# A change to a kernel

A Trainium2 kernel in Tile for eight cores. Each change is traced through the code before it is run; then its result is given, and at the end why.

## The inputs

From the reference program:

~~~python
kernel_name = 'mk_conv_preact_d2_conv_nchw384_a4d7be'
~~~

The reference program's inputs, by name, type and shape, before any split over the cores:

~~~text
x: bfloat16 [2, 384, 256, 256]
L0_conv_fft_filter: bfloat16 [384, 8, 5]
L0_conv_w_in: bfloat16 [384, 384]
L0_conv_w_dw: bfloat16 [384, 1, 3, 3]
L0_conv_w_out: bfloat16 [384, 192]
L1_conv_alpha_detail: bfloat16 [1, 384, 1, 1]
~~~

## The kernel

This version passes the check below. Parts that the changes do not touch are left out, as marked.

~~~python
from collections import deque
import numpy as np
import ml_dtypes
from concourse import mybir
import concourse.bass as bass
from concourse.libnrt import fabric_of, logical_to_physical_core_id, PhysicalAddress
from concourse.kernels.custom_comms.mesh import tile_mesh_alltoall_device, tile_mesh_allgather_device
BF = mybir.dt.bfloat16
FP = mybir.dt.float32
ACT = mybir.ActivationFunctionType
ALU = mybir.AluOpType
AX = mybir.AxisListType
GR = [list(range(8))]
CH = 578
GD = 36
NCH = 4 * CH
# ... lines 17 to 39 left out
def _tables():
# ... lines 41 to 49 left out
    selc = np.zeros((64, 64, 128), np.float32)
# ... lines 51 to 55 left out
    pm = np.zeros((128, 2), np.float32)
# ... lines 57 to 59 left out
    seld = np.zeros((9, 128, 128), np.float32)
    selh = np.zeros((18, 128, 128), np.float32)
    for ro in range(8):
        for co in range(16):
            o = _px(ro, co)
            for dy in (-1, 0, 1):
                for dx in (-1, 0, 1):
# ... lines 67 to 71 left out
                    if r == -1 and 0 <= c < 16:
                        h, st = c, 16
                    elif r == 8 and 0 <= c < 16:
                        h, st = 32 + c, 16
                    elif c == -1 and 0 <= r < 8:
                        h, st = 64 + r, 8
                    elif c == 16 and 0 <= r < 8:
                        h, st = 80 + r, 8
                    else:
                        h, st = {(-1, -1): 96, (-1, 16): 98, (8, -1): 100, (8, 16): 102}[(r, c)], 1
                    selh[tap, o, h] = 1
                    selh[9 + tap, o, h + st] = 1
    t["seld"] = seld
    t["selh"] = selh
# ... lines 86 to 115 left out
    for i, (n, m) in enumerate(cfg):
# ... lines 117 to 121 left out
    gm = np.zeros((128, 3, 32), np.float32)
    gmt = np.zeros((32, 3, 128), np.float32)
    for b in range(3):
        for p in range(128):
            gm[p, b, (b * 128 + p) // 12] = 1.0 / 96
            gmt[(b * 128 + p) // 12, b, p] = 1
    t["gm"], t["gmt"] = gm, gmt
    return t
def kernel(tc, ins, outs):
    nc = tc.nc
    x, out = ins["x"], outs[0]
    filt, w_in = ins["L0_conv_fft_filter"], ins["L0_conv_w_in"]
    w_dw, w_out = ins["L0_conv_w_dw"], ins["L0_conv_w_out"]
    alpha = ins["L1_conv_alpha_detail"]
    pid = nc.partition_id()
# ... lines 137 to 139 left out
    d_pm = nc.inline_tensor(tb["pm"], "t_pm")
    d_b64 = nc.inline_tensor(tb["b64"], "t_b64")
    d_selc = nc.inline_tensor(bf(tb["selc"]), "t_selc")
    d_seld = nc.inline_tensor(bf(tb["seld"]), "t_seld")
    d_selh = nc.inline_tensor(bf(tb["selh"]), "t_selh")
    d_am = nc.inline_tensor(tb["amain"], "t_am")
    d_ah = nc.inline_tensor(tb["ahalo"], "t_ah")
    d_kcs = nc.inline_tensor(bf(tb["kcs"]), "t_kcs")
    d_khs = nc.inline_tensor(bf(tb["khs"]), "t_khs")
    d_eps = nc.inline_tensor(np.broadcast_to(tb["eps"][:, None, :], (8, 128, 1)).astype(np.float32), "t_eps")
    d_gm = nc.inline_tensor(tb["gm"], "t_gm")
    d_gmt = nc.inline_tensor(tb["gmt"], "t_gmt")
# ... lines 152 to 158 left out
    G_d = [[nc.dram_tensor(f"G_d{b}{h}", [128, 8, 768], BF) for h in range(2)] for b in range(2)]
    X_d = [[nc.dram_tensor(f"X_d{b}{h}", [128, 8, 1536], BF) for h in range(2)] for b in range(2)]
    dma = nc.sync.dma_start
    evn = [0]
    def evict(o, i, w=None):
        evn[0] += 1
        if (evn[0] & 1 if w is None else w):
# ... lines 166 to 172 stand in the diff
            return pp.tile([128, 2, 1024], BF, name="psb", tag="ps")
        ident = cst.tile([128, 128], BF, name="ident")
        ones = cst.tile([128, 128], FP, name="ones")
        epst = cst.tile([128, 1], FP, name="epst")
        sc1 = [cst.tile([128, 3, 2], FP, name=f"sc1_{b}") for b in range(2)]
        Xn = [cst.tile([128, 2 * GX + G4], BF, name=f"Xn{i}") for i in range(2)]
        H2 = [cst.tile([115, G4], BF, name=f"H2{i}") for i in range(2)]
        KM = [cst.tile([128, 384], BF, name=f"KM{i}") for i in range(2)]
        KH = [cst.tile([115, 384], BF, name=f"KH{i}") for i in range(2)]
        am = cst.tile([128, 128], FP, name="am")
        ah = cst.tile([115, 128], FP, name="ah")
        hot = cst.tile([115, 128], FP, name="hot")
        idf = cst.tile([128, 128], FP, name="idf")
        epsd = cst.tile([128, 1], FP, name="epsd")
        alb = cst.tile([4, 12], BF, name="alb")
# ... lines 188 to 203 stand in the diff
                    for j in range(self.nj):
                        nc.vector.bn_stats(out=self.st[:, k, q * self.nj + j, :], in_=t[:, k, j * 512:(j + 1) * 512])
            def gather(self):
                pool, st = self.pool, self.st
                mv = pool.tile([128, 3, 2], FP, name="mv", tag="mv", bufs=1)
                for k in range(3):
                    nc.vector.bn_aggr(out=mv[:, k, :], in_=st[:, k])
                sq = pool.tile([128, 3, 1], FP, name="sq", tag="sq", bufs=1)
                nc.vector.tensor_tensor(sq[:], mv[:, :, 0:1], mv[:, :, 0:1], ALU.mult)
                nc.vector.tensor_tensor(mv[:, :, 1:2], mv[:, :, 1:2], sq[:], ALU.add)
                self.every = pool.tile([128, 8, 6], FP, name="every", tag="every", bufs=1)
                tile_mesh_allgather_device(tc, self.every[:], mv[:].rearrange("p a b -> p (a b)"), "R p f -> S p R f", replica_groups=GR, stream="a")
            def finish(self):
                pool = self.pool
                tot = pool.tile([128, 6], FP, name="tot", tag="tot", bufs=1)
                nc.vector.tensor_reduce(tot[:], self.every[:].rearrange("p r f -> p f r"), AX.X, ALU.add)
                pt = ps()
                for k in range(3):
                    nc.tensor.matmul(pt[0:32, 0, 0:2], lhsT=gm[:, k, :], rhs=tot[:, 2 * k:2 * k + 2], start=(k == 0), stop=(k == 2))
                gs_ = pool.tile([32, 2], FP, name="gs_", tag="gs_", bufs=1)
                nc.vector.tensor_copy(gs_[:], pt[0:32, 0, 0:2])
                g2 = pool.tile([32, 2], FP, name="g2", tag="g2", bufs=1)
                nc.vector.tensor_tensor(g2[:, 0:1], gs_[:, 0:1], gs_[:, 0:1], ALU.mult)
                nc.vector.tensor_tensor(g2[:, 0:1], gs_[:, 1:2], g2[:, 0:1], ALU.subtract)
                nc.scalar.activation(g2[:, 1:2], g2[:, 0:1], ACT.Sqrt, bias=epst[0:32, :])
                nc.vector.reciprocal(gs_[:, 1:2], g2[:, 1:2])
                pt = ps()
                for k in range(3):
                    nc.tensor.matmul(pt[:, 0, 2 * k:2 * k + 2], lhsT=gmt[:, k, :], rhs=gs_[:], start=True, stop=True)
                nc.vector.tensor_copy(sc1[self.b][:].rearrange("p a b -> p (a b)"), pt[:, 0, 0:6])
        class L1:
            def __init__(self, lp, kp, nland):
                self.lp = lp
                self.xb = deque((Xn[i], H2[i]) for i in range(2))
                self.xi = {}
                self.look = 1
                self.done = 0
                self.land = [kp.tile([128, 7, 1024], BF, name=f"land{i}") for i in range(nland)]
                self.nl = 0
# ... lines 243 to 260 stand in the diff
                nc.vector.tensor_tensor(sq[:, 0:1], mv[:, 0:1], mv[:, 0:1], ALU.mult)
                nc.vector.tensor_tensor(mv[:, 1:2], mv[:, 1:2], sq[:, 0:1], ALU.add)
                pt = ps()
                nc.tensor.matmul(pt[:, 0, 0:2], lhsT=ones[:], rhs=mv[:], start=True, stop=True)
                nc.vector.tensor_copy(mv[:], pt[:, 0, 0:2])
                nc.vector.tensor_tensor(sq[:, 0:1], mv[:, 0:1], mv[:, 0:1], ALU.mult)
                nc.vector.tensor_tensor(sq[:, 0:1], mv[:, 1:2], sq[:, 0:1], ALU.subtract)
                nc.scalar.activation(sq[:, 1:2], sq[:, 0:1], ACT.Sqrt, bias=epst[:])
                nc.vector.reciprocal(sq[:, 2:3], sq[:, 1:2])
                nc.vector.tensor_scalar(sq[:, 3:4], sq[:, 1:2], -1.0, None, ALU.add)
                nc.vector.scalar_tensor_tensor(KM[n][:, 0:128], idf[:], sq[:, 3:4], am[:], ALU.mult, ALU.add)
                nc.vector.scalar_tensor_tensor(KH[n][:, 0:128], hot[:], mv[0:115, 0:1], ah[:], ALU.mult, ALU.add)
                self.grp[g] += [mv, sq]
            def norm(self, i):
                g, e = divmod(i, 3)
                Xc, mv, sq = self.grp[g]
                X, H = self.xi[i] = self.xb.popleft()
                xv = X[:, GX:GX + G4].rearrange("p (r c f) -> p r c f", c=4, f=32)
                for hf in range(2):
                    nc.vector.tensor_scalar(xv[:, 0:16, :, hf * 16:hf * 16 + 16], Xc[:, hf, :, e].rearrange("p r (c f) -> p r c f", c=4),
                                            mv[:, 0:1], sq[:, 2:3], ALU.subtract, ALU.mult)
                for h0, h1, src, sh in ((0, 32, X[96:128], -1), (32, 33, X[127:128], -129), (33, 34, X[112:113], 127),
                                        (64, 96, X[0:32], 1), (96, 97, X[15:16], -127), (97, 98, X[0:1], 129),
# ... lines 284 to 289 stand in the diff
            def outs(self):
# ... lines 291 to 297 stand in the diff
                bufs = self.xi.pop(i)
                self.xb.append(bufs)
# ... lines 300 to 306 stand in the diff
                        nc.tensor.matmul(pt[:, u, 0:384], lhsT=Hh[:, pc + u, :], rhs=KH[n][:], start=False, stop=True)
                    sq = lp.tile([128, 2, 256], BF, name="sqr", tag="sqr")
# ... lines 309 to 324 stand in the diff
                            rank = arm.logical % 8
                            if rank == 0:
                                cc.wait_entry_barrier(synchronizes=[ld[:]])
                                cc.wait_inc(cc.sems[0], INC_TOTAL, acquire=[ld[:]])
                                continue
                            l0 = arm.logical - rank
                            dphys = logical_to_physical_core_id(l0, arm.node_id_4)
                            pa0 = PhysicalAddress.from_phys(dphys, node_id=arm.node_id_4) if isinstance(dphys, int) else dphys
                            mask = fab.reachable_engines(arm.pa.rid, arm.pa.pnc // 2, pa0.rid, pa0.pnc // 2)
# ... lines 334 to 340 stand in the diff
                nc.gpsimd.memset(X[:], 0.0)
                nc.gpsimd.memset(H[:], 1.0)
# ... lines 343 to 367 stand in the diff
            Wm = wp.tile([128, 48, 128], BF, name="Wm")
            WH = wp.tile([128, 48, 128], BF, name="WH")
            WE = wp.tile([128, 48, 96], BF, name="WE")
            gm = wp.tile([128, 3, 32], FP, name="gm")
            gmt = wp.tile([32, 3, 128], FP, name="gmt")
# ... lines 373 to 383 stand in the diff
                dma2(out=ident[:], in_=d_id[:])
                for h in range(2):
                    sl = slice(24 * h, 24 * h + 24)
                    ch = bass.ds(pid * 24 + 192 * h, 24)
                    dma2(out=nat[sl, 0:40], in_=filt[ch, :, :].rearrange("a k l -> a (k l)"))
                    dma2(out=nat[sl, 96:105], in_=w_dw[ch, :, :, :].rearrange("a o k l -> a (o k l)"))
                    dma2(out=nat[sl, 64 + 9 * h:73 + 9 * h], in_=w_dw[ch, :, :, :].rearrange("a o k l -> a (o k l)"))
                b64 = pr.tile([40, 64], FP, name="b64")
                dma2(out=b64[:], in_=d_b64[:])
                selt = pr.tile([128, 128, 128], BF, name="selt")
                selc, selh, seld = selt[0:64, 0:64], selt[64:82], selt[96:105]
# ... lines 395 to 408 stand in the diff
                wtap = pr.tile([128, 48], BF, name="wtap")
                w18, w9 = wtap[64:82], wtap[96:105]
                nc.scalar.copy(FT[:], pb[0:40, 0, 0:48])
                nc.scalar.copy(w18, pb[64:82, 0, 0:48])
                nc.scalar.copy(w9, pb[96:105, 0, 0:48])
                pt = ps()
                nc.tensor.matmul(pt[0:64, 0, 0:48], lhsT=b64[:], rhs=FT[:], start=True, stop=True)
                hh = pr.tile([64, 48], BF, name="hh")
                nc.scalar.copy(hh[:], pt[0:64, 0, 0:48])
                wo2 = pr.tile([128, 3, 2, 96], BF, name="wo2")
                for k in range(3):
                    nc.scalar.copy(wo2[:, k].rearrange("p c (r i) -> p c r i", i=12), wo[:, k, :].rearrange("p (r c i) -> p c r i", c=2, i=12))
                for k in range(3):
                    pb = ps(BF)
                    for j in range(3):
                        nc.tensor.transpose(pb[:, 0, j * 128:(j + 1) * 128], wn[:, j, k * 128:(k + 1) * 128], ident[:])
                    wv = winT[:, k, :].rearrange("p (s a i) -> p s a i", a=2, i=4)
                    for a in range(2):
                        nc.scalar.copy(wv[:, :, a, :], pb[:, 0, a * 192:(a + 1) * 192].rearrange("p (s i) -> p s i", i=4))
                for k in range(3):
                    pb = ps(BF)
                    for cc in range(2):
                        nc.tensor.transpose(pb[0:96, 0, cc * 128:(cc + 1) * 128], wo2[:, k, cc, :], ident[:])
# ... lines 432 to 444 stand in the diff
                        nc.tensor.matmul(pt[:, q // 8, (q % 8) * 48:(q % 8) * 48 + 48], lhsT=selc[:, g * 16 + q, :], rhs=hh[:], start=True, stop=True)
                    for k in range(2):
                        for r2 in range(2):
# ... lines 448 to 457 stand in the diff
                    nc.gpsimd.tensor_copy(WE[:, cs, 16 * h:16 * h + 16], Csb[:, cs, 112:128])
                    nc.gpsimd.tensor_copy(WE[:, cs, 32 + 16 * h:48 + 16 * h], Csb[:, cs, 0:16])
                    nc.gpsimd.tensor_copy(WE[:, cs, 64 + 8 * h:72 + 8 * h], Csb[:, cs, 15:128:16])
                    nc.gpsimd.tensor_copy(WE[:, cs, 80 + 8 * h:88 + 8 * h], Csb[:, cs, 0:128:16])
                for g in range(6):
                    pt = ps()
                    for q in range(8):
                        j = g * 8 + q
                        nc.tensor.matmul(pt[:, q // 4, (q % 4) * 128:(q % 4) * 128 + 128], lhsT=Csb[:, j, :], rhs=Dsb[:, j, :], start=True, stop=True)
                    nc.scalar.copy(Wm[:, g * 8:(g + 1) * 8, :].rearrange("p (a c) o -> p a (c o)", a=2), pt[:])
                for q in range(8):
# ... lines 469 to 522 stand in the diff
                        dma(out=T[:, hf].rearrange("p r a f -> p r (a f)"), in_=T_d[self.b][hf][:, :, s * 256:(s + 1) * 256])
                    return T
# ... lines 525 to 530 stand in the diff
                        ov = Eb[0:96, GD + i * CH:GD + (i + 1) * CH].rearrange("p (c f) -> p c f", f=34)[:, 0:16, 0:32].rearrange("p c (h f) -> p h c f", h=2)
                        iv = pt[0:96, 0, :].rearrange("p (h c f) -> p h c f", h=2, c=16)
                        if i % 2:
                            nc.vector.tensor_copy(ov, iv)
                        else:
                            nc.scalar.copy(ov, iv)
# ... lines 537 to 543 stand in the diff
                    for i in range(4):
                        pt = ps()
                        hv = Hv[:, i, 0:16, 0:32].rearrange("p c (h f) -> p h c f", h=2)
                        for ab in range(2):
                            j = ab * 24 + s * 4 + i
                            nc.tensor.matmul(pt[:, ab, :], lhsT=Wm[:, j, :], rhs=T[:, :, :, ab * 4 + i, :], start=True, stop=False)
                            nc.tensor.matmul(pt[:, ab, :], lhsT=WH[:, j, :], rhs=hv, start=False, stop=True)
                        ga = lp.tile([128, 512], BF, name="ga", tag="ga")
                        nc.scalar.activation(ga[:], pt[:, 0, :], ACT.Gelu)
                        ci = (s % 3) * 4 + i
# ... lines 554 to 589 stand in the diff
                            nc.vector.tensor_copy(gc[:, k * 2:k * 2 + 2].rearrange("p u a c -> p u (a c)"),
# ... lines 591 to 601 stand in the diff
                                for blk in range(3):
                                    nc.tensor.matmul(pt[:, u, blk * 128:(blk + 1) * 128], lhsT=xr[:, blk, k, u * 128:u * 128 + 128], rhs=ident[:], start=(blk == 0), stop=False)
# ... lines 604 to 647 stand in the diff
INC_TOTAL = 3 * 16 + 4 * 8
~~~

## The check

Each version is built for the chip and then run in the instruction-level simulator with its race detector on. The run must end, and the outputs must be finite and agree with the reference within bounds. A version can fail by a data race, a semaphore race, a deadlock, NaN or inf, wrong values, a read of memory that it has not written, or a refusal by the build. The simulator fills memory that was never written with NaN and refuses most reads of bytes that still belong to an earlier tile. Tile gives a tile its slot at its first write; tiles of one tag take their slots in the order in which the code first writes them, while other ready work may be reordered; a deadlock over slots is found when the kernel is built.

## Change 1, to the kernel above

~~~diff
--- before.py
+++ after.py
@@ -166,7 +166,7 @@
             nc.scalar.copy(o, i)
         else:
             nc.vector.tensor_copy(o, i)
-    with tc.sbuf_pool(name="cst", bufs=1) as cst, tc.psum_pool(name="ps", bufs=4) as pp:
+    with tc.sbuf_pool(name="cst", bufs=1) as cst, tc.psum_pool(name="ps", bufs=4) as pp, tc.manual_schedule():
         def ps(dt=FP):
             if dt is FP:
                 return pp.tile([128, 2, 512], FP, name="ps", tag="ps")
@@ -188,16 +188,17 @@
         al4 = cst.tile([4, 12], FP, name="al4")
         sel4 = cst.tile([4, 128], FP, name="sel4")
         al = cst.tile([128, 12], FP, name="al")
-        def xload(t, b, q, n):
-            dma(out=t, in_=x[b, :, q * n:(q + 1) * n, :].rearrange("(k c) h w -> c k (h w)", c=128))
+        def xload(t, b, q, n, eng=nc.sync):
+            eng.dma_start(out=t, in_=x[b, :, q * n:(q + 1) * n, :].rearrange("(k c) h w -> c k (h w)", c=128))
         class GN1:
-            def __init__(self, b, pool, n, tag, bufs):
+            def __init__(self, b, pool, n, tag, bufs, eng):
+                self.eng = eng
                 self.b, self.pool, self.n, self.tag, self.bufs = b, pool, n, tag, bufs
                 self.nj = n * 32 // 512
                 self.st = pool.tile([128, 3, 16, 6], FP, name="st", tag="st", bufs=1)
             def load(self, q):
                 t = self.pool.tile([128, 3, self.n * 32], BF, name="xs", tag=self.tag, bufs=self.bufs)
-                xload(t[:], self.b, q, self.n)
+                xload(t[:], self.b, q, self.n, self.eng)
                 return t
             def step(self, q, t):
                 for k in range(3):
@@ -243,18 +244,21 @@
                 self.grp = {}
                 self.pend = []
             def load(self, g):
-                Xc = self.lp.tile([128, 2, 16, 3, 64], BF, name="Xc", tag="Xc", bufs=2)
+                Xc = self.lp.tile([128, 2, 16, 3, 64], BF, name="Xc", tag="Xc", bufs=1)
                 for hf in range(2):
                     dma(out=Xc[:, hf].rearrange("p (r k) c f -> p r (k c f)", k=2), in_=X_d[g // 4][hf][:, :, (g % 4) * 384:(g % 4 + 1) * 384])
                 self.grp[g] = [Xc]
+            def bn(self, g, part):
+                Xc = self.grp[g][0]
+                if part == 0:
+                    self.st = self.lp.tile([128, 12, 6], FP, name="st1", tag="st1")
+                fl = Xc[:].rearrange("p h r e f -> p (h r e f)")
+                for j in range(part * 3, part * 3 + 3):
+                    nc.vector.bn_stats(out=self.st[:, j, :], in_=fl[:, j * 512:(j + 1) * 512])
             def stat(self, g):
                 lp = self.lp
                 n = g % 2
-                Xc = self.grp[g][0]
-                st = lp.tile([128, 12, 6], FP, name="st1", tag="st1")
-                fl = Xc[:].rearrange("p h r e f -> p (h r e f)")
-                for j in range(12):
-                    nc.vector.bn_stats(out=st[:, j, :], in_=fl[:, j * 512:(j + 1) * 512])
+                st = self.st
                 mv = lp.tile([128, 2], FP, name="mv1", tag="mv1")
                 nc.vector.bn_aggr(out=mv[:], in_=st[:])
                 sq = lp.tile([128, 4], FP, name="sq1", tag="sq1")
@@ -284,6 +288,8 @@
                                         (34, 42, X[14:128:16], -128), (42, 50, X[15:128:16], -128),
                                         (98, 106, X[0:128:16], 128), (106, 114, X[1:128:16], 128)):
                     dma(out=H[h0:h1, :], in_=src[:, GX + sh:GX + sh + G4])
+            def mask(self, i):
+                H = self.xi[i][1]
                 hm = H[:].rearrange("p (a f) -> p a f", f=32)
                 nc.vector.memset(hm[0:34, :, 0:1], 0.0)
                 nc.vector.memset(hm[64:98, :, 31:32], 0.0)
@@ -291,7 +297,7 @@
                 for f in self.pend:
                     f()
                 self.pend = []
-            def rnd(self, i):
+            def rnd(self, i, aux):
                 b, lp = i // 12, self.lp
                 n = (i // 3) % 2
                 ri = i % 12
@@ -300,7 +306,7 @@
                 X = bufs[0][:, GX:GX + G4].rearrange("p (r f) -> p r f", f=128)
                 Hh = bufs[1][:].rearrange("p (r f) -> p r f", f=128)
                 ot = lp.tile([128, 8, 16, 16], BF, name="ot", tag="ot")
-                for pc in range(0, 16, 2):
+                def front(pc):
                     pt = ps()
                     for u in range(2):
                         nc.tensor.matmul(pt[:, u, 0:384], lhsT=X[:, pc + u, :], rhs=KM[n][:], start=True, stop=False)
@@ -309,16 +315,30 @@
                     nc.scalar.activation(sq[:], pt[:, :, 128:384], ACT.Square)
                     dt = lp.tile([128, 2, 128], BF, name="det", tag="det")
                     nc.vector.tensor_tensor(dt[:], sq[:, :, 0:128], sq[:, :, 128:256], ALU.add)
+                    return pt, dt, pc
+                def back(pt, dt, pc):
                     nc.scalar.activation(dt[:], dt[:], ACT.Sqrt, bias=epsd[:])
                     for u in range(2):
                         nc.vector.scalar_tensor_tensor(ot[:, :, pc + u, :], dt[:, u].rearrange("p (r c) -> p r c", c=16), al[:, ri:ri + 1],
                                                        pt[:, u, 0:128].rearrange("p (r c) -> p r c", c=16), ALU.mult, ALU.add)
-                self.outs()
+                prev = None
+                for pc in range(0, 16, 2):
+                    cur = front(pc)
+                    if aux:
+                        aux.pop(0)()
+                    if prev:
+                        back(*prev)
+                    prev = cur
+                    if pc < 14:
+                        yield
+                back(*prev)
+                for f in aux:
+                    f()
+                if i + 1 < 24:
+                    self.mask(i + 1)
                 for h in range(2):
                     ld = self.land[self.nl % len(self.land)]
                     self.nl += 1
-                    if h and len(self.land) == 1:
-                        self.outs()
                     src = ot[:, h * 4:h * 4 + 4].rearrange("p r a c -> p (r a c)")
                     with tc.collective(replica_groups=GR, shared_outs=[ld[:]], sems=1, stream=f"g{self.nl % 2}", alternate_barrier_sems=True) as cc:
                         for arm in tc.SwitchCoreId([mybir.EngineType.Pool], n=128):
@@ -334,7 +354,10 @@
                             cc.remote_dma(ld[:, rank - 1, :], src, remote_sem=cc.sems[0], pid=pa0.pnc, routing_id=pa0.rid, dma_engine_mask=mask)
                     ov = out[b].rearrange("(s k) (p r) w -> s k p (r w)", k=48, r=8)[1:8, 4 * ri:4 * ri + 4, :, h * 1024:(h + 1) * 1024]
                     self.pend.append(lambda ov=ov, ld=ld: nc.gpsimd.dma_start(out=ov.rearrange("s k p f -> (k p) s f"), in_=ld[:], cond=(pid == 0)))
+                self.outs()
                 self.pend.append(lambda: nc.gpsimd.dma_start(out=out[b, 4 * ri:4 * ri + 4].rearrange("c (p r) w -> (c p) (r w)", r=8), in_=ot[:].rearrange("p r a c -> p (r a c)"), cond=(pid == 0)))
+                self.outs()
+                yield
             def addx(self, pool):
                 X = pool.tile([128, 2 * GX + G4], BF, name="Xn2")
                 H = pool.tile([115, G4], BF, name="H22")
@@ -343,25 +366,30 @@
                 self.xb.appendleft((X, H))
                 self.look = 2
             def prep(self, upto):
+                tasks = []
                 while self.done <= min(upto, 23):
-                    if self.done % 3 == 0:
-                        self.stat(self.done // 3)
-                    self.norm(self.done)
-                    if self.done % 3 == 0 and self.done < 21 and self.done // 3 != 3:
-                        self.load(self.done // 3 + 1)
+                    j = self.done
+                    g = j // 3
+                    if j % 3 == 0:
+                        tasks += [lambda p=p, g=g: self.bn(g, p) for p in range(4)]
+                        tasks.append(lambda g=g: self.stat(g))
+                    tasks.append(lambda j=j: self.norm(j))
+                    if j % 3 == 2 and g < 7 and g != 3:
+                        tasks.append(lambda g=g: self.load(g + 1))
                     self.done += 1
+                return tasks
             def steps(self):
                 self.load(0)
                 yield
-                self.prep(0)
-                yield
+                for t in self.prep(0):
+                    t()
+                    yield
+                self.mask(0)
                 for i in range(24):
+                    aux = self.prep(i + self.look)
                     if i == 9:
-                        self.load(4)
-                    self.prep(i + self.look)
-                    self.rnd(i)
-                    yield
-                self.outs()
+                        aux.append(lambda: self.load(4))
+                    yield from self.rnd(i, aux)
         with tc.sbuf_pool(name="l0w", bufs=1) as wp:
             winT = wp.tile([128, 3, 384], BF, name="winT")
             woutT = wp.tile([96, 2, 384], BF, name="woutT")
@@ -373,11 +401,10 @@
             Es = [wp.tile([128, 2 * GD + NCH], BF, name=f"Eb{i}") for i in range(2)]
             Hb = [wp.tile([128, NCH], BF, name=f"Hb{i}") for i in range(2)]
             with tc.sbuf_pool(name="prep", bufs=1) as pr, tc.sbuf_pool(name="gnp", bufs=3) as gp:
-                gn = GN1(0, gp, 32, "xs", 3)
+                gn = GN1(0, gp, 32, "xs", 3, nc.sync)
                 xs = [gn.load(q) for q in range(3)]
                 nc.vector.memset(epst[:], 1e-5)
                 nc.vector.memset(ones[:], 1.0 / 128)
-                nc.gpsimd.memset(WE[:], 0.0)
                 nat = pr.tile([48, 128], BF, name="nat")
                 nc.vector.memset(nat[:], 0.0)
                 dma2 = nc.scalar.dma_start
@@ -395,14 +422,16 @@
                 pm = pr.tile([128, 2], FP, name="pm")
                 wn = pr.tile([128, 3, 384], BF, name="wn")
                 wo = pr.tile([128, 3, 192], BF, name="wo")
-                dma2(out=wn[:], in_=w_in[:, :].rearrange("(k c) d -> c k d", c=128))
-                dma2(out=wo[:], in_=w_out[:, :].rearrange("(k c) d -> c k d", c=128))
                 dma2(out=pm[:], in_=d_pm[:])
-                dma2(out=selc, in_=d_selc[:])
-                dma2(out=seld, in_=d_seld[:])
-                dma2(out=selh, in_=d_selh[:])
-                dma2(out=gm[:], in_=d_gm[:])
-                dma2(out=gmt[:], in_=d_gmt[:])
+                dma3 = nc.gpsimd.dma_start
+                dma3(out=selc, in_=d_selc[:])
+                dma3(out=wn[:], in_=w_in[:, :].rearrange("(k c) d -> c k d", c=128))
+                dma3(out=seld, in_=d_seld[:])
+                dma3(out=wo[:], in_=w_out[:, :].rearrange("(k c) d -> c k d", c=128))
+                dma3(out=selh, in_=d_selh[:])
+                dma3(out=gm[:], in_=d_gm[:])
+                dma3(out=gmt[:], in_=d_gmt[:])
+                nc.gpsimd.memset(WE[:], 0.0)
                 pb = ps(BF)
                 nc.tensor.transpose(pb[:, 0, 0:48], nat[:], ident[0:48, 0:48])
                 FT = pr.tile([40, 48], FP, name="FT")
@@ -432,13 +461,13 @@
                     nc.scalar.copy(woutT[:, :, k * 128:(k + 1) * 128], pb[0:96, 0, 0:256].rearrange("p (c o) -> p c o", c=2))
                 Csb = pr.tile([128, 48, 128], BF, name="Csb")
                 Dsb = pr.tile([128, 48, 128], BF, name="Dsb")
-                def table(sel, rhs, dst, dve=0):
+                def table(sel, rhs, dst):
                     for g in range(8):
                         pt = ps()
                         for q in range(16):
                             nc.tensor.matmul(pt[:, q // 8, (q % 8) * 48:(q % 8) * 48 + 48], lhsT=sel[:, g * 16 + q, :], rhs=rhs, start=True, stop=True)
-                        evict(dst[:, :, g * 16:g * 16 + 16].rearrange("p c (h o) -> p h o c", h=2),
-                              pt[:, :, 0:384].rearrange("p h (o c) -> p h o c", c=48), g % 4 >= dve)
+                        nc.scalar.copy(dst[:, :, g * 16:g * 16 + 16].rearrange("p c (h o) -> p h o c", h=2),
+                                       pt[:, :, 0:384].rearrange("p h (o c) -> p h o c", c=48))
                 for g in range(4):
                     pt = ps()
                     for q in range(16):
@@ -448,10 +477,7 @@
                             o = (g * 2 + r2) * 16 + k * 8
                             iv = pt[:, r2, 0:384].rearrange("p (o c) -> p o c", c=48)
                             ov = Csb[:, :, o:o + 8].rearrange("p c o -> p o c")
-                            if r2:
-                                nc.vector.tensor_scalar(ov, iv, pm[:, k:k + 1], None, ALU.mult)
-                            else:
-                                nc.scalar.mul(ov, iv, pm[:, k:k + 1])
+                            nc.scalar.mul(ov, iv, pm[:, k:k + 1])
                 table(seld, w9, Dsb)
                 for h in range(2):
                     cs = slice(24 * h, 24 * h + 24)
@@ -469,54 +495,65 @@
                     if q + 3 < 8:
                         xs.append(gn.load(q + 3))
                     gn.step(q, xs[q])
+                table(selh, w18, WH)
+                for i in range(2):
+                    nc.gpsimd.memset(Hb[i][:], 0.0)
+                    nc.gpsimd.memset(Es[i][:], 0.0)
                 gn.gather()
-                table(selh, w18, WH, 2)
                 gn.finish()
                 for o, i_ in ((am, d_am), (ah, d_ah), (hot, d_hot), (idf, d_idf), (sel4, d_s4)):
-                    dma(out=o[:], in_=i_[:])
-                dma(out=epsd[:], in_=d_eps[bass.ds(pid, 1), :, :].rearrange("a p f -> (a p) f"))
-                dma(out=alb[:], in_=alpha[:, :, :, :].rearrange("a (g c) h w -> c (a h w g)", c=4))
+                    dma3(out=o[:], in_=i_[:])
+                dma3(out=epsd[:], in_=d_eps[bass.ds(pid, 1), :, :].rearrange("a p f -> (a p) f"))
+                dma3(out=alb[:], in_=alpha[:, :, :, :].rearrange("a (g c) h w -> c (a h w g)", c=4))
                 for i in range(2):
-                    dma(out=KM[i][:, 128:384], in_=d_kcs[bass.ds(pid, 1), :, :].rearrange("a p f -> (a p) f"))
-                    dma(out=KH[i][:, 128:384], in_=d_khs[bass.ds(pid, 1), :, :].rearrange("a p f -> (a p) f"))
+                    dma3(out=KM[i][:, 128:384], in_=d_kcs[bass.ds(pid, 1), :, :].rearrange("a p f -> (a p) f"))
+                    dma3(out=KH[i][:, 128:384], in_=d_khs[bass.ds(pid, 1), :, :].rearrange("a p f -> (a p) f"))
                     nc.gpsimd.memset(Xn[i][:], 0.0)
                     nc.gpsimd.memset(H2[i][:], 1.0)
-                    nc.gpsimd.memset(Hb[i][:], 0.0)
-                    nc.gpsimd.memset(Es[i][:], 0.0)
-                nc.vector.tensor_copy(al4[:], alb[:])
-                pt = ps()
-                nc.tensor.matmul(pt[:, 0, 0:12], lhsT=sel4[:], rhs=al4[:], start=True, stop=True)
-                nc.vector.tensor_copy(al[:], pt[:, 0, 0:12])
             class L0:
-                def __init__(self, b, lp, ngt, gstag, nt, nxc, nbig):
-                    self.b, self.lp, self.ngt, self.gstag, self.nt, self.nxc, self.nbig = b, lp, ngt, gstag, nt, nxc, nbig
+                def __init__(self, b, lp, ngt, nt, nxc, nbig, hq):
+                    self.hq = hq
+                    self.b, self.lp, self.ngt, self.nt, self.nxc, self.nbig = b, lp, ngt, nt, nxc, nbig
                 def a2a(self, dst, src):
                     tile_mesh_alltoall_device(tc, dst[:], src[:], "R p S f -> S p R f", replica_groups=GR, stream="a")
+                def xc_load(self, q):
+                    xc = self.lp.tile([128, 3, 512], BF, name="xc", tag="xc", bufs=self.nxc)
+                    xload(xc[:], self.b, q, 16)
+                    return xc
                 def in_conv(self):
                     b, lp = self.b, self.lp
-                    nxt = None
+                    xcs = [self.xc_load(q) for q in range(self.nxc)]
+                    def relay(q):
+                        xc = xcs[q]
+                        xr = lp.tile([128, 3, 2, 256], BF, name="xr", tag="xr")
+                        for blk in range(3):
+                            nc.vector.tensor_scalar(xr[:, blk].rearrange("p k (h c) -> p k h c", c=16),
+                                                    xc[:, blk].rearrange("p (h k w) -> p k h w", k=2, w=16),
+                                                    sc1[b][:, blk, 0:1], sc1[b][:, blk, 1:2], ALU.subtract, ALU.mult)
+                        if q + self.nxc < 16:
+                            xcs.append(self.xc_load(q + self.nxc))
+                        return xr
+                    nxt = relay(0)
                     for q in range(16):
                         hf, q8 = divmod(q, 8)
                         if q8 == 0:
                             tl = lp.tile([128, 8, 1536], BF, name="tl", tag="big", bufs=self.nbig)
                             tlv = tl[:].rearrange("p s (j f) -> p (s j) f", f=32)
-                        xc = lp.tile([128, 3, 512], BF, name="xc", tag="xc", bufs=self.nxc)
-                        xload(xc[:], b, q, 16)
-                        xr = lp.tile([128, 3, 2, 256], BF, name="xr", tag="xr")
-                        for blk in range(3):
-                            nc.vector.tensor_scalar(xr[:, blk].rearrange("p k (h c) -> p k h c", c=16),
-                                                    xc[:, blk].rearrange("p (h k w) -> p k h w", k=2, w=16),
-                                                    sc1[b][:, blk, 0:1], sc1[b][:, blk, 1:2], ALU.subtract, ALU.mult)
+                        xr = nxt
                         for k in range(2):
                             pt = ps()
                             for u in range(2):
                                 for blk in range(3):
                                     nc.tensor.matmul(pt[:, u, 0:384], lhsT=xr[:, blk, k, u * 128:u * 128 + 128], rhs=winT[:, blk, :], start=(blk == 0), stop=(blk == 2))
+                            if k == 0 and q < 15:
+                                nxt = relay(q + 1)
                             f0 = k * 16 + q8 * 2
                             evict(tlv[:, :, f0:f0 + 2].rearrange("p j f -> p f j"), pt[:, :, 0:384])
+                            if k == 0:
+                                yield 1.2
                         if q8 == 7:
                             self.a2a(T_d[b][hf], tl)
-                        yield
+                        yield 1.2
                 def tload(self, s):
                     T = self.lp.tile([128, 2, 8, 8, 32], BF, name="T", tag="T", bufs=self.nt)
                     for hf in range(2):
@@ -525,6 +562,8 @@
                 def estage(self, s, T):
                     H, Eb = Hb[s % 2], Es[s % 2]
                     for i in range(4):
+                        if i == 2:
+                            yield 1.1
                         pt = ps()
                         for ab in range(2):
                             nc.tensor.matmul(pt[0:96, 0, :], lhsT=WE[:, ab * 24 + s * 4 + i, :], rhs=T[:, :, :, ab * 4 + i, :], start=(ab == 0), stop=(ab == 1))
@@ -537,7 +576,8 @@
                     for h0, h1, src, sh in ((0, 32, Eb[0:32], -1), (32, 64, Eb[32:64], 1), (64, 80, Eb[64:80], -34), (80, 96, Eb[80:96], 34),
                                             (96, 98, Eb[15:32:16], -35), (98, 100, Eb[0:17:16], 33),
                                             (100, 102, Eb[47:64:16], -33), (102, 104, Eb[32:49:16], 35)):
-                        nc.scalar.dma_start(out=H[h0:h1, :], in_=src[:, GD + sh:GD + sh + NCH])
+                        self.hq.dma_start(out=H[h0:h1, :], in_=src[:, GD + sh:GD + sh + NCH])
+                    yield 1.1
                 def zstage(self, s, T, gt):
                     lp = self.lp
                     Hv = Hb[s % 2][:].rearrange("p (a c f) -> p a c f", a=4, f=34)
@@ -554,36 +594,40 @@
                         ov = gt[:].rearrange("p d (h c f) -> p c h d f", h=2, c=12)[:, ci]
                         nc.vector.tensor_tensor(ov, pt[:, 1, :].rearrange("p (h d f) -> p h d f", h=2, d=8),
                                                 ga[:].rearrange("p (h d f) -> p h d f", h=2, d=8), ALU.mult)
+                        yield 1.1
                 def spec(self):
                     Ts = {i: self.tload(i) for i in range(self.nt)}
-                    self.estage(0, Ts[0])
+                    yield from self.estage(0, Ts[0])
                     for s in range(6):
                         if s < 5:
-                            self.estage(s + 1, Ts[s + 1])
+                            yield from self.estage(s + 1, Ts[s + 1])
                         if s % 3 == 0:
                             gt = self.lp.tile([128, 8, 768], BF, name="gt", tag="gt", bufs=self.ngt)
-                        self.zstage(s, Ts.pop(s), gt)
+                        yield from self.zstage(s, Ts.pop(s), gt)
                         if s + self.nt < 6:
                             Ts[s + self.nt] = self.tload(s + self.nt)
                         if s % 3 == 2:
                             self.a2a(G_d[self.b][s // 3], gt)
-                        yield
                 def out_conv(self):
                     b, lp = self.b, self.lp
-                    for q in range(16):
+                    xcs = [self.xc_load(q) for q in range(self.nxc)]
+                    gsd = {}
+                    def gload(hf):
+                        gsd[hf] = gs = lp.tile([128, 2, 96, 32], BF, name="gs", tag="gt", bufs=self.ngt)
+                        for cc in range(2):
+                            dma(out=gs[:, cc].rearrange("p (r c) f -> p r (c f)", c=12), in_=G_d[b][cc][:, :, hf * 384:(hf + 1) * 384])
+                    def front(q):
                         hf, q8 = divmod(q, 8)
-                        if q8 == 0:
-                            gs = lp.tile([128, 2, 96, 32], BF, name="gs", tag=self.gstag, bufs=self.ngt if self.gstag == "gt" else 1)
-                            for cc in range(2):
-                                dma(out=gs[:, cc].rearrange("p (r c) f -> p r (c f)", c=12), in_=G_d[b][cc][:, :, hf * 384:(hf + 1) * 384])
-                            xl = lp.tile([128, 8, 1536], BF, name="xl", tag="big", bufs=self.nbig)
-                            xlv = xl[:].rearrange("p s (g k c f) -> p (s g) k c f", g=4, k=2, c=12)
-                        xc = lp.tile([128, 3, 512], BF, name="xc", tag="xc", bufs=self.nxc)
-                        xload(xc[:], b, q, 16)
+                        if q8 == 0 and hf not in gsd:
+                            gload(hf)
+                        gs = gsd[hf]
+                        xc = xcs[q]
                         xr = lp.tile([128, 3, 2, 256], BF, name="xr", tag="xr")
                         for blk in range(3):
                             nc.vector.tensor_copy(xr[:, blk].rearrange("p k (h c) -> p k h c", c=16),
                                                   xc[:, blk].rearrange("p (h k w) -> p k h w", k=2, w=16))
+                        if q + self.nxc < 16:
+                            xcs.append(self.xc_load(q + self.nxc))
                         gc = lp.tile([128, 4, 2, 96], BF, name="gc", tag="gc")
                         for k in range(2):
                             f0 = k * 16 + q8 * 2
@@ -591,11 +635,23 @@
                                                   gs[:].rearrange("p a c f -> p f (a c)")[:, f0:f0 + 2])
                         pb = ps(BF)
                         for v in range(4):
-                            k, u = divmod(v, 2)
                             for cc in range(2):
                                 nc.tensor.transpose(pb[0:96, 0, (v * 2 + cc) * 128:(v * 2 + cc + 1) * 128], gc[:, v, cc, :], ident[:])
                         gT = lp.tile([96, 8, 128], BF, name="gT", tag="gT")
                         evict(gT[:].rearrange("p a b -> p (a b)"), pb[0:96, 0, :])
+                        if q8 == 0 and hf == 0 and self.ngt > 1:
+                            gload(1)
+                        return xr, gT
+                    nxt = front(0)
+                    for q in range(16):
+                        hf, q8 = divmod(q, 8)
+                        if q8 == 0:
+                            xl = lp.tile([128, 8, 1536], BF, name="xl", tag="big", bufs=self.nbig)
+                            xlv = xl[:].rearrange("p s (g k c f) -> p (s g) k c f", g=4, k=2, c=12)
+                        xr, gT = nxt
+                        if q < 15:
+                            nxt = front(q + 1)
+                        yield .8
                         for k in range(2):
                             pt = ps()
                             for u in range(2):
@@ -604,44 +660,59 @@
                                 for cc in range(2):
                                     nc.tensor.matmul(pt[:, u, 0:384], lhsT=gT[:, (k * 2 + u) * 2 + cc, :], rhs=woutT[:, cc, :], start=False, stop=(cc == 1))
                             for u in range(2):
-                                evict(xlv[:, :, k, :, q8 * 2 + u], pt[:, u, 0:384].rearrange("p (s c) -> p s c", c=12))
+                                evict(xlv[:, :, k, :, q8 * 2 + u], pt[:, u, 0:384].rearrange("p (s c) -> p s c", c=12), u)
+                            if k == 0:
+                                yield .9
                         if q8 == 7:
                             self.a2a(X_d[b][hf], xl)
-                        yield
+                        yield .9
             with tc.sbuf_pool(name="l0a", bufs=2) as lp:
-                l0 = L0(0, lp, 2, "gt", 3, 3, 2)
-                for _ in l0.in_conv():
-                    pass
-                gn = GN1(1, lp, 16, "xs", 1)
+                l0 = L0(0, lp, 2, 3, 4, 2, nc.scalar)
+                gn = GN1(1, lp, 16, "xc", 4, nc.gpsimd)
+                xs = []
+                for n, _ in enumerate(l0.in_conv()):
+                    if n >= 29:
+                        if len(xs) < 2:
+                            xs.append(gn.load(len(xs)))
                 q = 0
-                for s, _ in enumerate(l0.spec()):
-                    for _ in range(3 if s < 4 else 2):
-                        gn.step(q, gn.load(q))
+                for n, _ in enumerate(l0.spec()):
+                    if n % 2 == 1 and q < 16:
+                        gn.step(q, xs[q])
                         q += 1
-                assert q == 16
-                gn.gather()
-                for s, _ in enumerate(l0.out_conv()):
-                    if s == 7:
+                        if len(xs) < 16:
+                            xs.append(gn.load(len(xs)))
+                for n, _ in enumerate(l0.out_conv()):
+                    if n == 4:
+                        gn.gather()
+                    elif n == 30:
                         gn.finish()
+                nc.vector.tensor_copy(al4[:], alb[:])
+                pt = ps()
+                nc.tensor.matmul(pt[:, 0, 0:12], lhsT=sel4[:], rhs=al4[:], start=True, stop=True)
+                nc.vector.tensor_copy(al[:], pt[:, 0, 0:12])
             with tc.sbuf_pool(name="l1", bufs=2) as lp1, tc.sbuf_pool(name="l1k", bufs=1) as kp:
-                l1 = L1(lp1, kp, 1)
+                l1 = L1(lp1, kp, 2)
                 B = l1.steps()
                 with tc.sbuf_pool(name="l0b", bufs=2) as lp:
-                    l0 = L0(1, lp, 1, "gt", 2, 2, 1)
-                    def l0steps():
-                        yield from l0.in_conv()
-                        yield from l0.spec()
-                        yield from l0.out_conv()
-                    lead, total = 6, 11
-                    done = 0
-                    for n, _ in enumerate(l0steps()):
-                        want = (n - lead) * total // (37 - lead) if n >= lead else 0
-                        while done < want:
+                    l0 = L0(1, lp, 1, 2, 2, 1, nc.scalar)
+                    state = [0.0, 0]
+                    rate = 9 * 8 / 135.0
+                    def run(gen):
+                        for c in gen:
+                            state[0] += c
+                            while state[1] < (state[0] - 18) * rate:
+                                next(B)
+                                state[1] += 1
+                    def gap(n):
+                        for _ in range(n):
                             next(B)
-                            done += 1
+                    run(l0.in_conv())
+                    gap(8)
+                    run(l0.spec())
+                    gap(8)
+                    run(l0.out_conv())
                 with tc.sbuf_pool(name="l1x", bufs=1) as xp:
                     l1.land += [xp.tile([128, 7, 1024], BF, name=f"landx{i}") for i in range(3)]
-                    l1.nl = 1
                     l1.addx(xp)
                     for _ in B:
                         pass
~~~

### Trace

1. Hunks in order.
- `tc.manual_schedule()` joins the outer with.
- `xload` and `GN1` take an engine.
- L1: `Xc` goes to bufs=1, `bn` is split from `stat`, and `mask` is split from `norm`. `rnd` becomes a generator with `front`/`back`, holding `pt` and `dt` across a yield. `outs()` moves, and `prep` returns tasks.
- Prep phase: several loads move to `dma3` (gpsimd), memsets move, and `table` evicts on ScalarE only.
- L0: `xc` is prefetched, `relay`/`front` run one iteration ahead, yields carry costs, and the `gs` load becomes `gload`.
- Driver: GN1 for b=1 shares tag "xc" with bufs 4, L1 gets two `land` tiles, `al` is built later, pacing goes by `rate`, and `l1.nl = 1` is gone.

2. Under a manual schedule the printed order matters, so each tag is checked for a first write placed before its slot's last reader. `Xc` has one slot. `load(g+1)` is queued after `norm(j)` with j%3==2, the last reader of group g, and `bn(g+1)` comes with j+1. Round 1 does norm(2) then load(1). Round 2 does four `bn`, `stat`, norm(3).

3. Group 3 is the exception: `if i == 9: aux.append(lambda: self.load(4))`. With `look` = 1, round 9 prepares only j=10. Then load(4) would need the slot while norm(11) in round 10 still reads it. Is `look` 2 by then? Costs: in_conv 16×2.4 = 38.4. spec 6×2.2 + 24×1.1 = 39.6. out_conv 16×2.6 = 41.6. The sum is 119.6, and (119.6−18)×72/135 = 54.19, so 55 steps run, plus two gaps of 8: 71. B spends 1 + 6 yields before round 0 and 8 per round, so 71 = 7 + 64, stopping at the end of round 7. `addx` then sets `look = 2`. Round 8 prepares 9 and 10 and round 9 prepares 11, so norm(11) precedes load(4) in `aux`. The slot is free in that order.

4. Data for those loads: up to round 7 the last one is load(3), which reads X_d[0], finished in l0a. load(4) reads X_d[1] after the whole b=1 out_conv has been emitted.

5. X/H buffers: xb starts [0,1] and norm(0) takes 0. rnd(0) appends 0, giving [1,0], and norm(1) takes 1, so the buffer being read is never the one taken. After round 7, xb=[1] and `appendleft` makes [N,1]. rnd(8) appends 0, norm(9) takes N and norm(10) takes 1, last read in round 7. Round 9 appends N, and norm(11) takes 0, whose reads in round 8 are already emitted. mask(i+1) follows all `aux`, so `xi[i+1]` exists. It comes after the H DMAs and before the matmuls of round i+1.

6. KM/KH: stat(4) falls in round 10 and writes index 0, last used in round 8. Rounds 9 to 11 use index 1. stat(3) in round 8 writes index 1 while rounds 6 to 8 use 0. No overlap of an unread value.

7. `front`/`back`: front(0), front(2), back(0), front(4). `det` has two slots, and the third tile comes after back(0). `aux.pop(0)()` runs at most eight times and the rest are drained by `for f in aux: f()`. The last `back(*prev)` handles pc=14, so all 16 columns of `ot` are written before the sends.

8. PSUM: "ps" has four tiles of 4 KiB, 16 KiB in all. L1 keeps one `pt` over a yield, and inside a step two plus `stat`'s. L0 yields only after evicting its own tile. Could L0 run out while L1 holds one? Slots come from a free pool, so three remain for L0, whose `pb`/`pt` are each consumed before the next few. At most three are live in a step. No cycle shows.

9. Tag "xc" in l0a, 4 slots. in_conv relays block 15 before yield 28. GN1 loads begin at n=29 and 30. In spec, 12 + 24 = 36 yields give 18 odd n, so 16 steps finish at n=31, each stepping before loading q+2. The entries are the same [128,3,512] BF. out_conv prefetches four after that. For n=16, nj = 1 and 16 `st` slots are filled.

10. Run-ahead in L0: `xr` and `gT` have two slots, and relay(q+1) or front(q+1) takes the slot of q−1. In l0b, nxc=2: relay(0) reads xc0 and only then loads xc2. ngt=1: gload(1) happens in front(8), after front(7) has read gs. For ngt=2, gload(1) follows front(0). "big" with one slot: the next `tl` or `xl` follows the a2a of the earlier one.

11. Space in l0b, bytes per partition, small tiles rounded to 32 and GX taken as about 129 (its line is left out): cst 25184, l0w 58368, l1 24256, land 28672, l0b 16384+24576+12288+6144+6144+2048+3072+4096 = 74752. Sum 211232 against about 208 KiB, so about 1.6 KiB are left. Against before, land adds 14336 and Xc gives back 12288. In l0a the fourth xc replaces the old xs of equal size. l1x needs 3×14336 + about 8.7 KiB, less than the closed l0b.

12. Landing buffers: both halves of a round use different tiles, and `self.outs()` emits their reads before the next round reuses them. Streams g1, g0 alternate without the old parity break. The closures over `ot`, `b`, `ri` are called in the same round. The sender lines are untouched.

13. Moved work in prep: WE is zeroed on gpsimd before the `WE[...]` copies, Hb and Es before L0, and `alb`/`sel4` are loaded before `al`, which is built before L1. The dtypes on the moved queues match what HWDGE already carried; the Trainium skill's DMA page allows casts only on GpSimd, so moving to it loses nothing. gpsimd touches no PSUM. `evict(..., u)` picks DVE for 0 and ACT for 1.

14. Weighing: no printed line shows a read before its write or a slot cycle. The riskiest access is load(4) into the single `Xc` slot, closed by 71 steps ending at round 7 with `self.look = 2`. The tight l0b space and the unseen manual-schedule slot policy leave some doubt. The forecast is a pass.

Verdict before the run: it passes the check (chance of passing: 73 in 100).

### Result

The version passed the check.

## Why change 1 passed

A near version deadlocked:

~~~text
concourse.bass_interp.DeadlockException: Deadlock detected!
Tile xc_1591 (needed by I-1592, InstDMACopy from kernel.py::192) is waiting for a slot of tag 'xc' (without tag= or offset=, a tile's tag is its name) of pool 'l0a' (bufs=4); all of that tag's slots are held by xc_1587, xc_1589, xs_1548, xs_1577.
If the tiles on a line above must be live at the same time, raise bufs= for their tag or give some of them another tag.
Core 0, ins I-1594, InstDMACopy from kernel.py::618 deadlocked waiting for instruction I-1592, InstDMACopy from kernel.py::192 to start in instruction I-1594
[cut]
~~~

From that version to this one:

~~~diff
--- before.py
+++ after.py
@@ -677,5 +677,5 @@
                 q = 0
                 for n, _ in enumerate(l0.spec()):
-                    if n % 3 == 2 and q < 14:
+                    if n % 2 == 1 and q < 16:
                         gn.step(q, xs[q])
                         q += 1
@@ -683,11 +683,6 @@
                             xs.append(gn.load(len(xs)))
                 for n, _ in enumerate(l0.out_conv()):
-                    if q < 16 and n > 2:
-                        gn.step(q, xs[q])
-                        q += 1
-                        if len(xs) < 16:
-                            xs.append(gn.load(len(xs)))
-                        if q == 16:
-                            gn.gather()
+                    if n == 4:
+                        gn.gather()
                     elif n == 30:
                         gn.finish()
~~~

The place where it could most easily have broken is tag "xc" in `l0a`: four slots, shared by `GN1(1, lp, 16, "xc", 4, nc.gpsimd)` and `out_conv`. On its first `next`, `out_conv` runs `xcs = [self.xc_load(q) for q in range(self.nxc)]`, four tiles, before any yield at which the driver can step the statistics.

`spec` yields 12 + 24 = 36 times. With `if n % 2 == 1 and q < 16:`, the sixteenth `gn.step` comes at n = 31, so every `xs` tile has had its last reader in code order before that prefetch. All four slots can be freed.

The near version used `n % 3 == 2`: twelve steps in 36 yields, with 2 + 12 = 14 tiles loaded. Two stayed unread, and their steps stood in `out_conv` under `n > 2`, behind the prefetch. Two `xs` plus the last three `xc` need five slots. The message shows this: `xc_1591`, the fourth prefetch, waits while `xc_1587`, `xc_1589`, `xs_1548` and `xs_1577` hold all four. The deciding rule is that of the manual schedule: each engine issues its instructions in the order in which the code writes them, so the two steps stay on VectorE behind `front(0)`, which needs the `gs` load, and that load stands behind the waiting prefetch. The message adds which tiles hold the four slots, and that I-1594, the `gs` load at line 618, waits for I-1592 to start.

On a chip. No chip run of this version is shown, and a pass in the simulator leaves that open.

The trace in hindsight. The forecast was right. Step 9 decided it: 36 yields, 18 odd n, sixteen steps done at n = 31, then the four prefetches. Step 14 ranks load(4) into `Xc` as riskiest. That risk is real and closed by 71 steps ending at round 7, which recounts correctly, but the near run broke on "xc", which step 9 had closed without naming what an unfinished step would do.

Step 11 is false in one number: "about 8.7 KiB" should be 4896 + 4352 = 9248 bytes, about 9.0 KiB, on its own guess for GX. Its total of 211232 recounts. It rests on that left-out line; the passed build settles the doubt about space in `l0b`. Step 12 leaves the sender lines open. The pass also settles, for the checker, the manual-schedule slot doubt.

To carry over. When two generators share a pool tag under a fixed order, count the yields of the first and check that every tile it feeds has had its last reader before the next one's prefetch claims the slots.
